# A change to a kernel

A Trainium2 kernel in raw Bass. Each change is traced through the code before it is run; then its result is given, and at the end why.

## The inputs

From the reference program:

~~~python
kernel_name = 'mk_seq_postln_d2_jaxref_r8_02b5e2'
~~~

The reference program's inputs, by name, type and shape:

~~~text
L0_attn_x: float32 [4, 256, 256]
L0_attn_wq: float32 [256, 256]
L0_attn_wk: float32 [256, 256]
L0_attn_wv: float32 [256, 256]
L0_attn_wo: float32 [256, 256]
L0_attn_fq1_w: float32 [16, 16]
L0_attn_fq1_b: float32 [16]
L0_attn_fq2_w: float32 [16, 16]
L0_attn_fq2_b: float32 [16]
L0_attn_fk1_w: float32 [16, 16]
L0_attn_fk1_b: float32 [16]
L0_attn_fk2_w: float32 [16, 16]
L0_attn_fk2_b: float32 [16]
L0_attn_norm_w: float32 [16]
L0_ffn_W_gate: float32 [16, 256]
L0_ffn_W_qkv: float32 [768, 256]
L1_attn_qkv_w: float32 [6144, 256]
L1_attn_out_w: float32 [256, 2048]
L1_attn_gate_w: float32 [2048, 256]
L1_attn_norm_w: float32 [2048]
L1_ffn_norm1_w: float32 [256]
L1_ffn_norm2_w: float32 [256]
L1_ffn_wq: float32 [256, 2048]
L1_ffn_wk: float32 [256, 512]
L1_ffn_wv: float32 [256, 512]
L1_ffn_wo: float32 [2048, 256]
L1_ffn_gate_w: float32 [256, 8]
L1_ffn_w1: float32 [8, 256, 512]
L1_ffn_w3: float32 [8, 256, 512]
L1_ffn_w2: float32 [8, 512, 256]
~~~

## The kernel

This version passes the check below. Parts that the changes do not touch are left out, as marked.

~~~python
from contextlib import ExitStack
import numpy as np
import concourse.bass as bass
from concourse import mybir
F32 = mybir.dt.float32
F32R = mybir.dt.float32r
BF16 = mybir.dt.bfloat16
ALU = mybir.AluOpType
ACT = mybir.ActivationFunctionType
X = mybir.AxisListType.X
P = 128
LEAD = 8
EPS = 1e-5
BATCH, SEQ, D = 4, 256, 256
TOK = BATCH * SEQ
NT = TOK // P
KD = D // P
TPB = SEQ // P
CAUSAL = 384
H0, HD0 = 16, 16
H1, HD1 = 32, 64
PAIRS = H1 // 2
# ... lines 23 to 34 left out
        self.ps = ctx.enter_context(nc.psum_tensor("ps", [P, 8, 512], F32))
# ... lines 36 to 64 left out
def need(eng, sem, value):
    if value > 0:
        eng.wait_ge(sem, value)
# ... lines 68 to 85 left out
def layer0_linear_attention(c):
    nc, ps = c.nc, c.ps
# ... lines 88 to 90 left out
    with ExitStack() as ctx:
        def sb(name, shape, dt=F32):
            return c.tile(ctx, "a_" + name, shape, dt)
# ... lines 94 to 107 left out
        s_m = sb("s_m", [P, 8, CAUSAL])
# ... lines 109 to 115 left out
        pe_sems = p_ps, map_ps, s_ps, pv_ps, o_turned, on_turned, wo_ps = c.sems(ctx, "a", "p_ps map_ps s_ps pv_ps o_turned on_turned wo_ps")
        dve_sems = x_split, w_hi, w_split, v_copied, qmap_ready, kmap_ready, sm_ready, sum_ready, var_ready, r_ready, on_ready, oT_ready, y_ready, bias_ready = c.sems(
            ctx, "a", "x_split w_hi w_split v_copied qmap_ready kmap_ready sm_ready sum_ready var_ready r_ready on_ready oT_ready y_ready bias_ready")
        act_sems = x_hi, p_ready, qrows_ready, second_q, second_k, o_ready, sq_ready, sd_ready = c.sems(
# ... lines 120 to 146 left out
        def _(dve):
# ... lines 148 to 167 left out
            with dve.Fori(0, BATCH // SLOTS) as i:
                def at(u):
                    return SLOTS * i + u
                def prepare(u):
                    dve.wait_ge(pv_ps, LEAD + QUADS * (SLOTS * i + u) - QUADS * SLOTS + QUADS)
                    dve.tensor_scalar(v_pad[:, u].rearrange("p t h r -> p (t h) r")[:, :, 0:HD0],
                                      v_all[:, bass.ds(at(u) * TPB, TPB), :].rearrange("p t (h d) -> p (t h) d", h=H0), 1.0, None, ALU.mult).then_inc(v_copied, 1)
                    dve.wait_ge(map_ps, LEAD + 2 * at(u) + 1)
                    for par in range(2):
                        dve.wait_ge(second_q, LEAD + 2 * at(u) + par + 1)
                        dve.wait_ge(qrows_ready, LEAD + 4 * at(u))
                        dve.scalar_tensor_tensor(q_par[:, par].rearrange("p k s -> p (k s)"), ps[:, 3, :], vecs[:, 0:1],
                                                 second[:, par].rearrange("p k s -> p (k s)"), ALU.add, ALU.mult).then_inc(qmap_ready, 1)
                    dve.wait_ge(map_ps, LEAD + 2 * at(u) + 2)
                    dve.wait_ge(second_k, LEAD + at(u) + 1)
                    dve.scalar_tensor_tensor(k_map[:].rearrange("p k s -> p (k s)"), ps[:, 5, :], vecs[:, 2:3],
                                             second[:, 2].rearrange("p k s -> p (k s)"), ALU.add, ALU.mult).then_inc(kmap_ready, 1)
                def masks(u, quad):
                    for h in range(4 * quad, 4 * quad + 4):
                        dve.wait_ge(s_ps, LEAD + H0 * at(u) + h + 1)
                        dve.wait_ge(pv_ps, LEAD + QUADS * at(u) + quad - 1)
                        dve.tensor_tensor(s_m[:, h % 8, :], ps[:, 3 + h % 4, 0:CAUSAL], c.tri, ALU.mult).then_inc(sm_ready, 1)
                def moments(u):
                    dve.wait_ge(sq_ready, LEAD + TPB * (at(u) + 1))
                    dve.tensor_reduce(stat[:, 0, :], o_sq[:].rearrange("p t (h d) -> p (t h) d", h=H0), X, ALU.add).then_inc(sum_ready, 1)
                    dve.wait_ge(sum_ready, LEAD + at(u) + 1)
                    dve.tensor_scalar(stat[:, 1, :], stat[:, 0, :], 1.0 / HD0, EPS, ALU.mult, ALU.add).then_inc(var_ready, 1)
                def scale(u):
# ... lines 196 to 204 left out
                def add(u):
                    dve.wait_ge(wo_ps, LEAD + at(u) + 1)
                    dve.tensor_tensor(c.y[:, bass.ds(at(u) * TPB, TPB), :], ps[:, 2, :].rearrange("p (t d) -> p t d", t=TPB),
                                      c.x[:, bass.ds(at(u) * TPB, TPB), :], ALU.add).then_inc(y_ready, 1)
# ... lines 209 to 225 left out
        def _(act):
            give_lead(act, act_sems)
            for n in range(2):
                half = slice(n * 512, (n + 1) * 512)
                act.wait_ge((x_in, x_in_2)[n], 16)
                act.activation(c.xTh[:, :, half], c.xT[:, :, half], ACT.Copy).then_inc(x_hi, 1)
            for n in range(12):
# ... lines 233 to 238 left out
                act.activation(dst, ps[:, n % 8, :], ACT.Copy).then_inc(p_ready, 1)
            act.wait_ge(bias_ready, LEAD + 2)
            act.wait_ge(zeroed, 3)
            with act.Fori(0, BATCH // SLOTS) as i:
                def prepare(u):
                    act.wait_ge(map_ps, LEAD + 2 * (SLOTS * i + u) + 1)
                    act.wait_ge(kmap_ready, LEAD + SLOTS * i + u)
                    for par in range(2):
                        act.activation(second[:, par].rearrange("p k s -> p (k s)"), ps[:, 4, :], ACT.Identity, bias=par_bias[:, par:par + 1],
                                       scale=c.parity[:, par:par + 1]).then_inc(second_q, 1)
# ... lines 249 to 251 left out
                    for g in range(4):
                        rows = slice(32 * g, 32 * g + 32)
                        act.activation(q_rows[rows, 2 * g:2 * g + 2].rearrange("p h k s -> p (h k s)"), q_par[rows].rearrange("p h k s -> p (h k s)"),
                                       ACT.Copy).then_inc(qrows_ready, 1)
                def outputs(u):
                    for half in range(2):
                        act.wait_ge(pv_ps, LEAD + QUADS * (SLOTS * i + u) + 2 * half + 2)
                        act.wait_ge(o_turned, LEAD + TPB * (SLOTS * i + u))
                        act.activation(o_sb[:, half, :], ps[:, 7 * half, :], ACT.Copy).then_inc(o_ready, 1)
                def squares(u):
                    for t in range(TPB):
                        act.wait_ge(o_turned, LEAD + TPB * (SLOTS * i + u) + t + 1)
                        act.wait_ge(sum_ready, LEAD + SLOTS * i + u)
                        act.activation(o_sq[:, t, :].rearrange("p (h d) -> p h d", h=H0), ps[:, 1 + t, :].rearrange("p (h r) -> p h r", h=H0)[:, :, 0:HD0],
                                       ACT.Square).then_inc(sq_ready, 1)
# ... lines 267 to 278 left out
        def _(pe):
# ... lines 280 to 301 left out
            with pe.Fori(0, BATCH // SLOTS) as i:
                def at(u):
                    return SLOTS * i + u
                def prepare(u):
                    pe.wait_ge(sm_ready, LEAD + H0 * at(u))
# ... lines 307 to 312 left out
                def scores(u, quad):
                    if quad == 0:
                        pe.wait_ge(kmap_ready, LEAD + at(u) + 1)
                    pe.wait_ge(qrows_ready, LEAD + 4 * at(u) + (2 if quad == 0 else 4))
                    for h in range(4 * quad, 4 * quad + 4):
                        m, q = h // 8, q_rows[:, h % 8, h // 8, :]
                        bank = ps[:, 3 + h % 4, :]
                        if h >= 4:
                            pe.wait_ge(sm_ready, LEAD + H0 * at(u) + h - 3)
                        pe.matmul(bank[:, 0:SEQ], k_map[:, m, 0:P], q, start=True, stop=True)
                        pe.matmul(bank[:, SEQ:CAUSAL], k_map[:, m, P:SEQ], q[:, P:SEQ], start=True, stop=True).then_inc(s_ps, 1)
                def values(u, quad):
                    if quad == 0:
                        pe.wait_ge(v_copied, LEAD + at(u) + 1)
                    if quad % 2 == 0:
                        pe.wait_ge(o_ready, LEAD + 2 * at(u) + quad // 2 - 1)
                    pe.wait_ge(sm_ready, LEAD + H0 * at(u) + 4 * quad + 4)
                    out = ps[:, 7 * (quad // 2), quad % 2 * SEQ:(quad % 2 + 1) * SEQ]
                    for q in range(4):
                        h = 4 * quad + q
                        pe.matmul(out[PAD * q:PAD * (q + 1), :], v_pad[:, u, 0, h, :], s_m[:, h % 8, 0:SEQ], start=True, stop=False)
                    for q in range(4):
                        h = 4 * quad + q
                        mm = pe.matmul(out[PAD * q:PAD * (q + 1), P:SEQ], v_pad[:, u, 1, h, :], s_m[:, h % 8, SEQ:CAUSAL], start=False, stop=True)
                    mm.then_inc(pv_ps, 1)
# ... lines 338 to 344 left out
                def turn_back(u):
                    pe.wait_ge(on_ready, LEAD + TPB * (at(u) + 1))
# ... lines 347 to 381 left out
def normalise(c, tag, src, dst, rms=False, turned=None, weight=None, store=False, following=None, rms_too=None):
    nc, ps = c.nc, c.ps
    with ExitStack() as ctx:
        def sb(name, shape, dt=F32):
            return c.tile(ctx, f"{tag}_{name}", shape, dt)
# ... lines 387 to 417 left out
        def _(dve):
            if rms:
                dve.wait_ge(stat_done, so["stat_done"] + NT)
                dve.tensor_scalar(var[:], sd[:], 1.0 / D, EPS, ALU.mult, ALU.add).then_inc(var_ready, 1)
            else:
# ... lines 423 to 428 left out
                dve.tensor_scalar(var[:], mv[:, :, 1], EPS, None, ALU.add).then_inc(var_ready, 1)
# ... lines 430 to 432 left out
            if rms_too is not None:
# ... lines 434 to 438 left out
                dve.tensor_scalar(rstd2[:], var[:], EPS, None, ALU.add).then_inc(var_ready, 1)
# ... lines 440 to 451 left out
            if turned in ("split", "both"):
                for n in range(4):
                    half, k = n // 2, n % 2
                    dve.wait_ge(hi_ready, so["hi_ready"] + n + 1)
                    cols = slice(half * 512, (half + 1) * 512)
                    if weight is None:
                        dve.tensor_tensor(c.xTl[:, k, cols], ps[:, n, :], c.xTh[:, k, cols].bitcast(F32), ALU.subtract).then_inc(lo_ready, 1)
# ... lines 459 to 462 left out
        def _(act):
            if rms:
                for t in range(NT):
                    if t >= 1:
                        act.wait_ge(stat_done, so["stat_done"] + t)
                    act.activation(junk[:], src[:, t, :], ACT.Square, accum_out=sd[:, t:t + 1]).then_inc(stat_done, 1)
# ... lines 469 to 477 left out
            for n in range(4 if turned else 0):
# ... lines 479 to 483 left out
                if weight is None:
                    act.activation(to, ps[:, n, :], ACT.Copy).then_inc(hi_ready, 1)
                else:
                    act.activation(to, ps[:, n, :], ACT.Copy, scale=wcol[:, k:k + 1]).then_inc(hi_ready, 1)
# ... lines 488 to 505 left out
def layer0_gated_attention(c, following):
    nc, ps = c.nc, c.ps
# ... lines 508 to 512 left out
    with ExitStack() as ctx:
        def sb(name, shape, dt=F32):
            return c.tile(ctx, "g_" + name, shape, dt)
        wh, wl = c.wh_gated, c.wl_gated
        z_T = sb("z_T", [H0, TOK])
        gate = sb("gate", [P, 6, NT, H0])
# ... lines 519 to 535 left out
        pe_sems = z_ps, lg_ps, kv_ps, q_ps, kT_ps, s_ps, t_ps, pv_ps, o_turned = c.sems(
# ... lines 537 to 556 left out
        def _(dve):
            give_lead(dve, dve_sems)
            link = Chain(dve, chain, LEAD)
            z, e, cand, one_hot, top_hot, eq = (gate[:, n] for n in range(6))
# ... lines 561 to 566 left out
            dve.tensor_tensor(z, logits, wide(nmax), ALU.add).then_inc(z_ready, 1)
            dve.wait_ge(e_ready, LEAD + 1)
            dve.tensor_reduce(esum, e, X, ALU.add)
# ... lines 570 to 573 left out
            link(dve.scalar_tensor_tensor(cand, eq, -16.0, c.iota.unsqueeze(1).broadcast_to((P, NT, H0)), ALU.mult, ALU.add))
# ... lines 575 to 578 left out
            for t in range(NT):
# ... lines 580 to 584 left out
                dve.tensor_reduce(v_pad[:, t, 0:HD0], picked[:, 1].rearrange("p h d -> p d h"), X, ALU.add)
                link(dve.tensor_reduce(k_tok[:, t, :], picked[:, 0].rearrange("p h d -> p d h"), X, ALU.add))
# ... lines 587 to 590 left out
            for n in range(4):
                half, par = n // 2, n % 2
                dve.wait_ge(kT_ps, LEAD + n + 1)
                for g in range(2, 4) if half else ():
                    rows = slice(32 * g, 32 * g + 32)
                    dve.tensor_copy(k_rows[rows, 2 * g + par, half * 512:(half + 1) * 512], ps[rows, 1 + n, :]).then_inc(kT_copied, 1)
            with dve.Fori(0, BATCH // SLOTS) as i:
                dve.wait_ge(pv_ps, LEAD + QUADS * i)
                for u in range(SLOTS):
                    s = SLOTS * i + u
                    dve.tensor_scalar(q_T[:, u], q_all[:, :, bass.ds(s * SEQ, SEQ)], 1.0, None, ALU.mult)
                    dve.tensor_scalar(v_seq[:, u], v_pad[:, bass.ds(s * TPB, TPB), :], 1.0, None, ALU.mult).then_inc(copied, 1)
                for n in range(ITEMS + 9):
                    if n < ITEMS:
# ... lines 605 to 607 left out
                        dve.tensor_reduce(neg_max[:, n % 4, 1:2], ps[:, n % 3, P:CAUSAL], X, ALU.max, negate=True).then_inc(nm_ready, 1)
                    m = n - 3
                    if 0 <= m < ITEMS:
                        dve.wait_ge(t_ps, LEAD + ITEMS * i + m + 1)
                        dve.wait_ge(pv_ps, LEAD + QUADS * i + m // 4 - 1)
                        dve.tensor_copy(probsT[:, m % 8, :], ps[:, 3 + m % 2, 0:CAUSAL]).then_inc(pT_ready, 1)
                    for u in range(SLOTS):
                        for t, at in enumerate((22, 24)):
                            if n == H0 * u + at:
                                seq = TPB * (SLOTS * i + u) + t
# ... lines 618 to 624 left out
                                dve.tensor_tensor(c.y[:, tile, :], o_tok[:, t].rearrange("p h d -> p (h d)").unsqueeze(1), c.x[:, tile, :], ALU.add)
        @block.scalar
        def _(act):
            give_lead(act, act_sems)
            for n in range(2):
                act.wait_ge(z_ps, LEAD + n + 1)
                act.activation(z_T[:, n * 512:(n + 1) * 512], ps[0:H0, 5 + n, :], ACT.Copy).then_inc(z_copied, 1)
            act.wait_ge(z_ready, LEAD + 1)
            act.activation(gate[:, 1], gate[:, 0], ACT.Exp).then_inc(e_ready, 1)
            for n in range(4):
                act.wait_ge(q_ps, LEAD + n + 1)
                act.activation(q_all[:, n // 2, n % 2 * 512:(n % 2 + 1) * 512], ps[:, 1 + n, :], ACT.Copy, scale=float(HD0) ** -0.5).then_inc(q_ready, 1)
            act.wait_ge(padded, LEAD + 4)
            for n in range(4):
                half, par = n // 2, n % 2
                act.wait_ge(kT_ps, LEAD + n + 1)
                for g in range(2 if half else 4):
                    rows = slice(32 * g, 32 * g + 32)
                    act.activation(k_rows[rows, 2 * g + par, half * 512:(half + 1) * 512], ps[rows, 1 + n, :], ACT.Copy).then_inc(kT_ready, 1)
            with act.Fori(0, BATCH // SLOTS) as i:
                act.activation(table[:], c.iota[:, 0:1], ACT.Exp)
                for n in range(ITEMS + 5):
                    if n < ITEMS:
                        act.wait_ge(nm_ready, LEAD + ITEMS * i + n + 1)
                        act.wait_ge(t_ps, LEAD + ITEMS * i + n - 3)
                        for b, cols in enumerate((slice(0, P), slice(P, CAUSAL))):
                            ex = act.activation(probs[:, n % 4, cols], ps[:, n % 3, cols], ACT.Exp, bias=neg_max[:, n % 4, b:b + 1])
                        ex.then_inc(p_ready, 1)
                    for u in range(SLOTS):
                        for half, at in enumerate((12, 20)):
                            if n == H0 * u + at:
                                act.wait_ge(pv_ps, LEAD + QUADS * i + 4 * u + 2 * half + 2)
                                act.wait_ge(o_turned, LEAD + TPB * (SLOTS * i + u))
                                act.activation(o_sb[:, half, :], ps[:, 6 + half, :], ACT.Copy).then_inc(o_ready, 1)
        @block.tensor
        def _(pe):
            give_lead(pe, pe_sems)
            for n in range(2):
                half = slice(n * 512, (n + 1) * 512)
                split_product(pe, ps[0:H0, 5 + n, :], lambda k: wh[:, k, QKV:], lambda k: wl[:, k, QKV:],
                              lambda k: c.xTh[:, k, half], lambda k: c.xTl[:, k, half], range(KD)).then_inc(z_ps, 1)
            for n in range(4):
# ... lines 667 to 671 left out
                m, half = n // 2, slice(n % 2 * 512, (n % 2 + 1) * 512)
                split_product(pe, ps[:, 1 + n, :], lambda k: wh[:, k, m * P:(m + 1) * P], lambda k: wl[:, k, m * P:(m + 1) * P],
                              lambda k: c.xTh[:, k, half], lambda k: c.xTl[:, k, half], range(KD)).then_inc(q_ps, 1)
            for t in range(NT):
                tok = slice(t * P, (t + 1) * P)
# ... lines 677 to 694 left out
            with pe.Fori(0, BATCH // SLOTS) as i:
                def scores(n):
                    u, h = n // H0, n % H0
                    m, rows = h // 8, k_rows[:, h % 8, :]
                    bank = ps[:, n % 3, :]
                    if h == 0:
                        pe.wait_ge(copied, LEAD + SLOTS * i + u + 1)
                    pe.wait_ge(p_ready, LEAD + ITEMS * i + (n - 2 if n >= 3 else 0))
                    pe.matmul(bank[:, 0:CAUSAL], c.ident16[:], c.neg16[:], start=True, stop=False)
                    pe.matmul(bank[:, 0:P], q_T[:, u, m, 0:P], rows[:, bass.ds((SLOTS * i + u) * SEQ, P)], start=False, stop=False)
                    pe.matmul(bank[:, P:CAUSAL], q_T[:, u, m, P:SEQ], rows[:, bass.ds((SLOTS * i + u) * SEQ, SEQ)], start=False, stop=True).then_inc(s_ps, 1)
# ... lines 706 to 711 left out
                def values(quad):
                    u, j = quad // 4, quad % 4
                    pe.wait_ge(pT_ready, LEAD + ITEMS * i + 4 * quad + 4)
                    if j % 2 == 0:
                        pe.wait_ge(o_ready, LEAD + 2 * (SLOTS * i + u) + j // 2 - 1)
                    out = ps[:, 6 + j // 2, j % 2 * SEQ:(j % 2 + 1) * SEQ]
                    for q in range(4):
                        pe.matmul(out[PAD * q:PAD * (q + 1), :], v_seq[:, u, 0, :], probsT[:, (4 * quad + q) % 8, 0:SEQ], start=True, stop=False)
                    for q in range(4):
                        mm = pe.matmul(out[PAD * q:PAD * (q + 1), P:SEQ], v_seq[:, u, 1, :], probsT[:, (4 * quad + q) % 8, SEQ:CAUSAL],
                                       start=False, stop=True)
                    mm.then_inc(pv_ps, 1)
                def turn_outputs(u, t):
                    pe.wait_ge(o_ready, LEAD + 2 * (SLOTS * i + u) + 2)
                    pe.wait_ge(o_scaled, LEAD + TPB * (SLOTS * i + u) + t)
# ... lines 727 to 730 left out
                for n in range(ITEMS + 9):
                    if n < ITEMS:
                        scores(n)
                    if 2 <= n < ITEMS + 2:
                        turn(n - 2)
                    if n >= 7 and (n - 7) % 4 == 0 and (n - 7) // 4 < QUADS:
                        values((n - 7) // 4)
# ... lines 738 to 740 left out
class DecayWeights:
    PROJ = KD * 4 * P
    def __init__(self, c, ctx):
        def sb(name, shape, dt=F32):
            return c.tile(ctx, "d_" + name, shape, dt)
# ... lines 746 to 757 left out
        self.qk_high, self.qk_split, self.g_high, self.g_split, self.v_high, self.v_split, self.o_scaled, self.o_high, self.o_split = c.sems(
            ctx, "d", "qk_high qk_split g_high g_split v_high v_split o_scaled o_high o_split")
    def projections(self, tile, cols):
        return tile.rearrange("p (k n) -> p k n", k=KD)[:, :, cols]
    def load_qk(self, sp, n):
        cols = slice(0, 2 * P)
        source = self.projections(self.c.dram["w_decay"][n % PAIRS][:, 0:self.PROJ], cols)
        sp.dma_start(self.projections(self.stage[:, 0:self.PROJ], cols), source).then_inc(self.qk_in, 16)
    def load_g(self, sp, n):
        cols = slice(2 * P, 3 * P)
        source = self.projections(self.c.dram["w_decay"][n % PAIRS][:, 0:self.PROJ], cols)
        sp.dma_start(self.projections(self.stage[:, 0:self.PROJ], cols), source).then_inc(self.g_in, 16)
    def load_v(self, sp, n):
        for j in range(2):
            source = self.projections(self.c.dram["w_decay"][(2 * n + j) % PAIRS][:, 0:self.PROJ], slice(3 * P, 4 * P))
            sp.dma_start(self.stage_v[:, :, j, :], source).then_inc(self.v_in, 16)
    def load_o(self, sp, n):
        sp.dma_start(self.stage[:, self.PROJ:], self.c.dram["w_decay"][n % PAIRS][:, self.PROJ:]).then_inc(self.o_in, 16)
    def split_qk(self, pool, n):
        qk = self.projections(self.stage[:, 0:self.PROJ], slice(0, 2 * P))
        wh, wl = self.wh[:, :, 0:2 * P], self.wl[:, :, 0:2 * P]
        pool.wait_ge(self.qk_in, 16 * (n + 1))
        pool.tensor_tensor(wh, qk, self.nought[:].unsqueeze(1).broadcast_to((P, KD, 2 * P)), ALU.add).then_inc(self.qk_high, 1)
        pool.wait_ge(self.qk_high, n + 1)
        pool.tensor_tensor(wl, qk, wh.bitcast(F32), ALU.subtract).then_inc(self.qk_split, 1)
    def split_g(self, pool, n):
        g = self.projections(self.stage[:, 0:self.PROJ], slice(2 * P, 3 * P))
        wh, wl = self.wh[:, :, 2 * P:], self.wl[:, :, 2 * P:]
        pool.wait_ge(self.g_in, 16 * (n + 1))
        pool.tensor_tensor(wh, g, self.nought[:].unsqueeze(1).broadcast_to((P, KD, P)), ALU.add).then_inc(self.g_high, 1)
        pool.wait_ge(self.g_high, n + 1)
        pool.tensor_tensor(wl, g, wh.bitcast(F32), ALU.subtract).then_inc(self.g_split, 1)
    def split_v(self, pool, n):
        stage, wh, wl = (t[:].rearrange("p k j n -> p (k j n)") for t in (self.stage_v, self.wvh, self.wvl))
        pool.wait_ge(self.v_in, 32 * (n + 1))
        pool.tensor_tensor(wh, stage, self.nought[:].broadcast_to((P, KD * 2 * P)), ALU.add).then_inc(self.v_high, 1)
        pool.wait_ge(self.v_high, n + 1)
        pool.tensor_tensor(wl, stage, wh.bitcast(F32), ALU.subtract).then_inc(self.v_split, 1)
    def split_o(self, pool, n):
        wo, norm_w = self.stage[:, self.PROJ:self.PROJ + D], self.stage[:, self.PROJ + D:].broadcast_to((P, D))
        pool.wait_ge(self.o_in, 16 * (n + 1))
        pool.tensor_tensor(self.wo[:], wo, norm_w, ALU.mult).then_inc(self.o_scaled, 1)
        pool.wait_ge(self.o_scaled, n + 1)
        pool.tensor_tensor(self.wo_hi[:], self.wo[:], self.nought[:].broadcast_to((P, D)), ALU.add).then_inc(self.o_high, 1)
        pool.wait_ge(self.o_high, n + 1)
        pool.tensor_tensor(self.wo_lo[:], self.wo[:], self.wo_hi[:].bitcast(F32), ALU.subtract).then_inc(self.o_split, 1)
    def load(self, sp):
# ... lines 805 to 807 left out
        self.load_o(sp, 0)
    def prepare(self, pool):
# ... lines 810 to 814 left out
        self.split_o(pool, 0)
def layer1_decay_attention(c, pre, following):
    nc, ps = c.nc, c.ps
    HALF = TOK // 2
    STEPS = 2 * PAIRS
    with ExitStack() as ctx:
        def sb(name, shape, dt=F32):
            return c.tile(ctx, "d_" + name, shape, dt)
        wh, wl, wvh, wvl = pre.wh, pre.wl, pre.wvh, pre.wvl
        q_hi, q_lo = (w[:].rearrange("p k n -> p (k n)")[:, 0:HALF] for w in (c.wh_gated, c.wl_gated))
        k_hi, k_lo = (w[:].rearrange("p k n -> p (k n)")[:, HALF:HALF + 2 * P].rearrange("p (b n) -> p b n", b=2) for w in (c.wh_gated, c.wl_gated))
        decay = sb("decay", [P, 2, CAUSAL])
# ... lines 827 to 834 stand in the diff
        gated_hi = sb("gated_hi", [P, HALF], F32R)
        gated_lo = sb("gated_lo", [P, HALF], F32R)
        ones = sb("ones", [P, 1])
        stat = sb("stat", [P, 3, NT])
        first_keys = k_T[:].rearrange("p (b n) -> p b n", b=2)[:, :, 0:P]
        (decay_in,) = c.sems(ctx, "d", "decay_in")
        qk_ps, v_ps, g_ps, s_ps, pv_ps, op_ps, ss_ps = c.sems(ctx, "d", "qk_ps v_ps g_ps s_ps pv_ps op_ps ss_ps")
        sm_ready, og_ready, out_lo, qk_lo, var_ready, rs_ready = c.sems(ctx, "d", "sm_ready og_ready out_lo qk_lo var_ready rs_ready")
        qk_out, v_out, g_out, out_hi, qk_hi, sq_ready, acc_out, sd_ready = c.sems(ctx, "d", "qk_out v_out g_out out_hi qk_hi sq_ready acc_out sd_ready")
        sq_added, zeros = c.sems(ctx, "d", "sq_added zeros")
        block = ctx.enter_context(nc.Block())
        GATE_OF, VALUES_OF = 7, 6
        @block.sync
        def _(sp):
            sp.dma_start(decay[:], c.dram["decay"][0]).then_inc(decay_in, 16)
            pre.load_qk(sp, 1)
            pre.load_g(sp, 1)
            pre.load_o(sp, 1)
            pre.load_v(sp, 1)
            for s in range(STEPS):
                if s + 1 < STEPS:
                    sp.wait_ge(sm_ready, 2 * s + 2)
                    sp.dma_start(decay[:], c.dram["decay"][(s + 1) % PAIRS]).then_inc(decay_in, 16)
                if s + 2 < STEPS:
                    sp.wait_ge(pre.qk_split, s + 2)
# ... lines 860 to 870 stand in the diff
            pool.memset(sq_sum[:], 0.0).then_inc(zeros, 1)
# ... lines 872 to 893 stand in the diff
                dve.wait_ge(qk_hi, 2 * s + 1)
                dve.tensor_tensor(q_lo, q_T[:], q_hi.bitcast(F32), ALU.subtract).then_inc(qk_lo, 1)
            def low_keys(s):
                dve.wait_ge(qk_hi, 2 * s + 2)
                dve.tensor_tensor(k_lo, first_keys, k_hi.bitcast(F32), ALU.subtract).then_inc(qk_lo, 1)
            def mask(s, b):
# ... lines 900 to 912 stand in the diff
                dve.tensor_tensor(gated_lo[:], gated[:], gated_hi[:].bitcast(F32), ALU.subtract).then_inc(out_lo, 1)
            def variance(half):
                cols = slice(4 * half, 4 * half + 4)
                dve.wait_ge(ss_ps, half + 1)
                dve.tensor_scalar(stat[:, 0, cols], ps[:, 3, 0:4], 1.0 / (H1 * HD1), EPS, ALU.mult, ALU.add).then_inc(var_ready, 1)
            def scale(half):
                cols = slice(4 * half, 4 * half + 4)
                dve.wait_ge(sd_ready, half + 1)
                dve.reciprocal(stat[:, 2, cols], stat[:, 1, cols]).then_inc(rs_ready, 1)
                dve.wait_ge(rs_ready, 2 * half + 1)
                dve.tensor_scalar(stat[:, 0, cols], stat[:, 2, cols], 0.5, None, ALU.mult).then_inc(rs_ready, 1)
                dve.wait_ge(rs_ready, 2 * half + 2)
# ... lines 925 to 941 stand in the diff
                        dve.scalar_tensor_tensor(c.y[:, t, :], c.y[:, t, :], stat[:, 0, t:t + 1], c.x[:, t, :], ALU.mult, ALU.add)
            variance(1)
            scale(1)
            dve.wait_ge(op_ps, STEPS)
            for t in range(4, NT):
                dve.scalar_tensor_tensor(c.y[:, t, :], ps[:, t // 2 % 2, t % 2 * D:(t % 2 + 1) * D], stat[:, 0, t:t + 1], c.x[:, t, :], ALU.mult, ALU.add)
        @block.scalar
        def _(act):
            def queries(s):
                act.wait_ge(qk_ps, 2 * s + 1)
                act.activation(q_T[:], ps[:, 2, :], ACT.Silu).then_inc(qk_out, 1)
                act.wait_ge(qk_out, 2 * s + 1)
                act.activation(q_hi, q_T[:], ACT.Copy).then_inc(qk_hi, 1)
            def keys(s):
                act.wait_ge(qk_ps, 2 * s + 2)
                act.activation(k_T[:], ps[:, 4, :], ACT.Silu).then_inc(qk_out, 1)
                act.wait_ge(qk_out, 2 * s + 2)
                act.activation(k_hi, first_keys, ACT.Copy).then_inc(qk_hi, 1)
            def root(half):
                cols = slice(4 * half, 4 * half + 4)
                act.wait_ge(var_ready, half + 1)
                act.activation(stat[:, 1, cols], stat[:, 0, cols], ACT.Sqrt).then_inc(sd_ready, 1)
            def values_of(n):
# ... lines 965 to 991 stand in the diff
        def _(pe):
            def tokens(s):
                half = s // PAIRS
                return slice(half * HALF, (half + 1) * HALF)
            def clear():
                for bank in range(2):
                    pe.matmul(ps[:, bank, :], c.warm16[:, 0:P], c.warm16[:], start=True, stop=False, skip_group_check=True)
            def project_in(s, cols, bank):
                return split_product(pe, ps[:, bank, :], lambda k: wh[:, k, cols], lambda k: wl[:, k, cols],
# ... lines 1001 to 1006 stand in the diff
                pe.wait_ge(pre.v_split, n + 1)
                first = tokens(2 * n).start
                for b in range(2):
                    for t in (2 * b, 2 * b + 1):
                        cols = slice(first + t * P, first + (t + 1) * P)
                        mm = split_product(pe, ps[:, 3 + 2 * b, t % 2 * D:(t % 2 + 1) * D], lambda k: c.xTh[:, k, cols], lambda k: c.xTl[:, k, cols],
                                           lambda k: wvh[:, k].rearrange("p j n -> p (j n)"), lambda k: wvl[:, k].rearrange("p j n -> p (j n)"), range(KD))
                    mm.then_inc(v_ps, 1)
            def gates_in(s):
                pe.wait_ge(pre.g_split, s + 1)
# ... lines 1017 to 1026 stand in the diff
                    for n, (k, q) in enumerate(((k_hi, q_lo), (k_lo, q_hi), (k_hi, q_hi))):
                        for bank, rows in heads:
                            pe.matmul(bank[:, 0:SEQ], k[rows, b, :], q[rows, queries], start=(n == 0), stop=(n == 2))
                    for bank, rows in heads:
                        mm = pe.matmul(bank[:, SEQ:CAUSAL], k_T[rows, late], q_T[rows, late], start=True, stop=True)
# ... lines 1032 to 1044 stand in the diff
                for o, ws, ready in ((gated_hi, (pre.wo_lo, pre.wo_hi), out_hi), (gated_lo, (pre.wo_hi,), out_lo)):
                    pe.wait_ge(ready, s + 1)
                    for t in range(4):
                        for w in ws:
                            mm = pe.matmul(ps[:, t // 2, t % 2 * D:(t % 2 + 1) * D], o[:, t * P:(t + 1) * P], w[:], start=False, stop=False, skip_group_check=True)
                mm.then_inc(op_ps, 1)
            def squares(half):
                pe.wait_ge(sq_added, PAIRS * (half + 1))
                pe.wait_ge(zeros, 2)
                for t in range(4):
                    mm = pe.matmul(ps[:, 3, t:t + 1], sq_sum[:, (4 * half + t) * P:(4 * half + t + 1) * P], ones[:], start=True, stop=True)
# ... lines 1056 to 1076 stand in the diff
        def sb(name, shape, dt=F32):
            return c.tile(ctx, "e_" + name, shape, dt)
        self.stage = sb("stage", [P, 1 + GROUP, KD, P])
        self.wh = sb("wh", [P, 1 + GROUP, KD, P], F32R)
        self.wl = sb("wl", [P, 1 + GROUP, KD, P], F32R)
        self.wv = sb("wv", [P, KD, HKV * P])
        self.wvh = sb("wvh", [P, KD, HKV * P], F32R)
        self.wvl = sb("wvl", [P, KD, HKV * P], F32R)
        self.rope = sb("rope", [P, 4, 512])
        self.loaded, self.tables_in, self.hi = c.sems(ctx, "e", "loaded tables_in hi")
# ... lines 1087 to 1101 left out
def layer1_grouped_attention(c, pre, spent):
    nc, ps = c.nc, c.ps
    PIECES = 1 + GROUP
    with ExitStack() as ctx:
        def sb(name, shape, dt=F32):
            return c.tile(ctx, "e_" + name, shape, dt)
# ... lines 1108 to 1120 left out
        probs = sb("probs", [P, 4, CAUSAL])
        probsT = sb("probsT", [P, 2, CAUSAL])
# ... lines 1123 to 1126 left out
        pe_sems = proj_ps, v_ps, s_ps, t_ps, pv_ps, wo_ps = c.sems(ctx, "e", "proj_ps v_ps s_ps t_ps pv_ps wo_ps")
# ... lines 1128 to 1155 left out
        def half_of(key):
            return slice(key[1] % 2 * 512, (key[1] % 2 + 1) * 512)
# ... lines 1158 to 1167 left out
        def _(pool):
            give_lead(pool, pool_sems)
            def rotate(key, count, slot):
                pool.wait_ge(turned_ps, count)
                dst = k_T[:, half_of(key)] if key[0] == "k" else q_T[:, key[1] // 2 % 2, half_of(key)]
                pool.tensor_tensor(dst, by_cos[:, slot, :], by_sin[:, slot, :], ALU.add).then_inc(roped, 1)
            for n, key in enumerate(first):
                rotate(key, LEAD + n + 1, n % 2)
            with pool.Fori(0, HKV) as g:
                for t in range(ITEMS + 2):
                    if 1 <= t <= ITEMS:
# ... lines 1179 to 1181 left out
                        pool.tensor_tensor(probs[:, u % 4, P:CAUSAL], probs[:, u % 4, P:CAUSAL], rsum[:, u % 4, 1:2].broadcast_to((P, SEQ)), ALU.mult).then_inc(pn_ready, 1)
# ... lines 1183 to 1188 left out
        def _(dve):
# ... lines 1190 to 1208 left out
            with dve.Fori(0, HKV) as g:
                for t in range(ITEMS + 3):
                    if t < ITEMS:
# ... lines 1212 to 1215 left out
                        dve.tensor_reduce(neg_max[:, t % 4, 1:2], bank[:, P:CAUSAL], X, ALU.max, negate=True).then_inc(nm_ready, 1)
# ... lines 1217 to 1221 left out
                    if t == 1:
                        dve.wait_ge(pv_ps, LEAD + ITEMS * g)
# ... lines 1224 to 1227 left out
                    if 2 <= t < ITEMS + 2 and t not in project_at:
                        u = t - 2
                        dve.wait_ge(t_ps, LEAD + ITEMS * g + u + 1)
                        dve.wait_ge(pv_ps, LEAD + ITEMS * g + u - 1)
                        dve.tensor_copy(probsT[:, u % 2, :], ps[:, 6, 0:CAUSAL]).then_inc(pT_ready, 1)
# ... lines 1233 to 1250 left out
            for bank in range(4):
                dve.tensor_tensor(c.y[:, 2 * bank:2 * bank + 2, :], ps[:, bank, :].rearrange("p (t d) -> p t d", t=2),
                                  c.x[:, 2 * bank:2 * bank + 2, :], ALU.add)
        @block.scalar
        def _(act):
            give_lead(act, act_sems)
            for t in range(NT):
                act.wait_ge(v_ps, LEAD + t + 1)
                act.activation(v_all[:, t, :], ps[:, 6 + t % 2, :], ACT.Copy).then_inc(v_ready, 1)
            with act.Fori(0, HKV) as g:
                act.activation(table[:], c.iota[:, 0:1], ACT.Exp)
                for t in range(ITEMS + 3):
                    if t < ITEMS:
# ... lines 1264 to 1266 left out
                        for b, cols in enumerate((slice(0, P), slice(P, CAUSAL))):
                            act.activation(probs[:, t % 4, cols], bank[:, cols], ACT.Exp, bias=neg_max[:, t % 4, b:b + 1],
                                           accum_out=sums[:, t % 4, b:b + 1]).then_inc(p_ready, 1)
                    if t >= 2 and t in project_at:
                        u = t - 2
                        act.wait_ge(t_ps, LEAD + ITEMS * g + u + 1)
                        act.wait_ge(pv_ps, LEAD + ITEMS * g + u - 1)
                        act.activation(probsT[:, u % 2, :], ps[:, 6, 0:CAUSAL], ACT.Copy).then_inc(pT_ready, 1)
                    if t >= 3:
                        u = t - 3
                        act.wait_ge(pv_ps, LEAD + ITEMS * g + u + 1)
                        act.wait_ge(wo_ps, LEAD + ITEMS * g + u - 1)
                        act.activation(o_hi[:, u % 2, :], ps[:, 7, 0:SEQ], ACT.Copy).then_inc(o_high, 1)
        @block.tensor
        def _(pe):
# ... lines 1282 to 1287 left out
            def project_v(t):
                if t >= 2:
                    pe.wait_ge(v_ready, LEAD + t - 1)
                tok = slice(t * P, (t + 1) * P)
# ... lines 1292 to 1308 left out
            with pe.Fori(0, HKV) as g:
                for t in range(ITEMS + 4):
                    if t < ITEMS:
# ... lines 1312 to 1317 left out
                        pe.matmul(bank[:, 0:CAUSAL], c.ident16[:], c.neg16[:], start=True, stop=False)
                        pe.matmul(bank[:, 0:P], q[:, 0:P], keys[:, 0:P], start=False, stop=False)
                        pe.matmul(bank[:, P:CAUSAL], q[:, P:SEQ], keys, start=False, stop=True).then_inc(s_ps, 1)
# ... lines 1321 to 1325 left out
                    if t >= 4:
# ... lines 1327 to 1329 left out
                        for o, ws, ready in ((o_hi, (wo_lo, wo_hi), o_high), (o_lo, (wo_hi,), o_low)):
                            pe.wait_ge(ready, LEAD + ITEMS * g + u + 1)
                            for h in range(TPB):
# ... lines 1333 to 1343 left out
                    if 3 <= t < ITEMS + 3:
# ... lines 1345 to 1350 left out
                        pe.matmul(out, v[:, TPB * b, :], s[:, 0:SEQ], start=True, stop=False)
                        pe.matmul(out[:, P:SEQ], v[:, TPB * b + 1, :], s[:, SEQ:CAUSAL], start=False, stop=True).then_inc(pv_ps, 1)
# ... lines 1353 to 1358 left out
        def sb(name, shape, dt=F32):
            return c.tile(ctx, "f_" + name, shape, dt)
# ... lines 1361 to 1382 left out
def layer1_experts(c, pre):
    nc, ps = c.nc, c.ps
    W1, W3, W2, WC = pre.W1, pre.W3, pre.W2, pre.WC
    FT = FF // P
    PARTS = (slice(W1, W3), slice(W3, W2), slice(W2, WC))
    GATHERS = 4
    with ExitStack() as ctx:
        def sb(name, shape, dt=F32):
            return c.tile(ctx, "f_" + name, shape, dt)
# ... lines 1392 to 1397 left out
        earlier = sb("earlier", [P, EXPERTS + 1, EXPERTS])
# ... lines 1399 to 1473 left out
        def _(dve):
# ... lines 1475 to 1495 left out
            dve.tensor_tensor(hot16[:].rearrange("p (t e) -> p t e", e=EXPERTS), hot1, hot2, ALU.add).then_inc(hot_ready, 1)
# ... lines 1497 to 1520 left out
            def weight_low(j, part):
                dve.wait_ge(w_high, 3 * j + part + 1)
                cols = PARTS[part]
                dve.tensor_tensor(wl[j % 2][:, cols], stage[j % 2][:, cols], wh[j % 2][:, cols].bitcast(F32), ALU.subtract).then_inc(w_split, 1)
# ... lines 1525 to 1529 left out
            def gate(n):
# ... lines 1531 to 1565 left out
            for g in range(GATHERS):
# ... lines 1567 to 1579 left out
                dve.tensor_scalar(var[:, two], mv[:, two, 1], EPS, None, ALU.add).then_inc(var_ready, 1)
# ... lines 1581 to 1586 left out
        def _(act):
            for n in range(2):
                act.wait_ge(z_ps, n + 1)
                act.activation(z_T[:, n * 512:(n + 1) * 512], ps[0:EXPERTS, n, :], ACT.Copy).then_inc(z_copied, 1)
# ... lines 1591 to 1593 left out
            def weight_high(j, part):
# ... lines 1595 to 1599 left out
                act.activation(wh[j % 2][:, PARTS[part]], stage[j % 2][:, PARTS[part]], ACT.Copy).then_inc(w_high, 1)
            def row_high(j):
                act.wait_ge(t_ps, j + 1)
                need(act, b_ps, 2 * (j - 1))
                for k in range(KD):
                    act.activation(xh[:, j % 2, k, :], ps[:, 6 + j % 2, k * TILE:(k + 1) * TILE], ACT.Copy, scale=pre.wcol[:, k:k + 1]).then_inc(x_high, 1)
# ... lines 1606 to 1609 left out
            def hidden_high(n):
# ... lines 1611 to 1613 left out
                act.activation(hidh[:, j % 2, 2 * g:2 * g + 2, :].rearrange("p f t -> p (f t)"), hid[:, n % 2, :], ACT.Copy).then_inc(hi_ready, 1)
# ... lines 1615 to 1694 left out
def build(nc, dram, out):
    with ExitStack() as ctx:
# ... lines 1697 to 1699 left out
        with ExitStack() as held:
            decay = DecayWeights(c, held)
# ... lines 1702 to 1790 left out
~~~

## The check

Each version is built for the chip and then run in the instruction-level simulator with its race detector on. The run must end, and the outputs must be finite and agree with the reference within bounds. A version can fail by a data race, a semaphore race, a deadlock, NaN or inf, wrong values, a read of memory that it has not written, or a refusal by the build. The simulator fills memory that was never written with NaN and refuses most reads of bytes that still belong to an earlier tile.

## Change 1, to the kernel above

~~~diff
--- before.py
+++ after.py
@@ -827,8 +827,8 @@
         q_T = sb("q_T", [P, HALF])
         k_T = sb("k_T", [P, HALF])
         v = sb("v", [P, 4, 2, P])
-        gate = sb("gate", [P, HALF])
-        s_m = sb("s_m", [P, 4, CAUSAL])
+        gate = sb("gate", [P, 2, HALF])
+        s_m = sb("s_m", [P, 2, 4, CAUSAL])
         sq = sb("sq", [P, HALF])
         sq_sum = sb("sq_sum", [P, TOK])
         gated = sb("gated", [P, HALF])
@@ -860,11 +860,12 @@
                     pre.load_qk(sp, s + 2)
                     sp.wait_ge(pre.g_split, s + 2)
                     pre.load_g(sp, s + 2)
-                    sp.wait_ge(pre.o_split, s + 2)
-                    pre.load_o(sp, s + 2)
-                if s % 2 == 1 and s + 3 < STEPS:
+                if s % 2 == 0 and s + 4 < STEPS:
                     sp.wait_ge(pre.v_split, s // 2 + 2)
                     pre.load_v(sp, s // 2 + 2)
+                if 1 <= s < STEPS - 1:
+                    sp.wait_ge(pre.o_split, s + 1)
+                    pre.load_o(sp, s + 1)
         @block.gpsimd
         def _(pool):
             pool.memset(ones[:], 1.0).then_inc(zeros, 1)
@@ -872,22 +873,23 @@
             pool.wait_ge(zeros, 2)
             pool.wait_ge(qk_ps, 2)
             pre.split_qk(pool, 1)
-            for s in range(STEPS):
+            for s in range(STEPS + 1):
                 if s + 1 < STEPS:
                     pool.wait_ge(g_ps, s + 1)
                     pre.split_g(pool, s + 1)
                 if s + 2 < STEPS:
                     pool.wait_ge(qk_ps, 2 * s + 4)
                     pre.split_qk(pool, s + 2)
-                if s + 1 < STEPS:
-                    pool.wait_ge(op_ps, s + 1)
-                    pre.split_o(pool, s + 1)
                 if s % 2 == 0 and s + 2 < STEPS:
                     pool.wait_ge(v_ps, s + 2)
                     pre.split_v(pool, s // 2 + 1)
-                cols = slice(s // PAIRS * HALF, (s // PAIRS + 1) * HALF)
-                pool.wait_ge(sq_ready, s + 1)
-                pool.tensor_tensor(sq_sum[:, cols], sq_sum[:, cols], sq[:], ALU.add).then_inc(sq_added, 1)
+                if s >= 1:
+                    cols = slice((s - 1) // PAIRS * HALF, ((s - 1) // PAIRS + 1) * HALF)
+                    pool.wait_ge(sq_ready, s)
+                    pool.tensor_tensor(sq_sum[:, cols], sq_sum[:, cols], sq[:], ALU.add).then_inc(sq_added, 1)
+                if 1 <= s < STEPS:
+                    pool.wait_ge(op_ps, s)
+                    pre.split_o(pool, s)
         @block.vector
         def _(dve):
             def low_queries(s):
@@ -900,13 +902,13 @@
                 dve.wait_ge(s_ps, 2 * s + b + 1)
                 if b == 0:
                     dve.wait_ge(decay_in, 16 * (s + 1))
-                    need(dve, pv_ps, s)
-                dve.tensor_tensor(s_m[:, 2 * b:2 * b + 2, :], ps[:, 2 + 2 * b:4 + 2 * b, 0:CAUSAL], decay[:], ALU.mult).then_inc(sm_ready, 1)
+                    need(dve, pv_ps, s - 1)
+                dve.tensor_tensor(s_m[:, s % 2, 2 * b:2 * b + 2, :], ps[:, 2 + 2 * b:4 + 2 * b, 0:CAUSAL], decay[:], ALU.mult).then_inc(sm_ready, 1)
             def gate_out(s):
                 dve.wait_ge(pv_ps, s + 1)
                 dve.wait_ge(g_out, s + 1)
                 need(dve, out_hi, s)
-                dve.scalar_tensor_tensor(gated[:], gate[:], 1.0, ps[:, VALUES_OF, :], ALU.add, ALU.mult).then_inc(og_ready, 1)
+                dve.scalar_tensor_tensor(gated[:], gate[:, s % 2, :], 1.0, ps[:, VALUES_OF, :], ALU.add, ALU.mult).then_inc(og_ready, 1)
             def low_out(s):
                 dve.wait_ge(out_hi, s + 1)
                 need(dve, op_ps, s)
@@ -925,17 +927,20 @@
             following.split(dve)
             low_queries(0)
             low_keys(0)
-            for s in range(STEPS):
-                mask(s, 0)
-                mask(s, 1)
-                gate_out(s)
-                if s == PAIRS + 2:
+            for s in range(STEPS + 1):
+                if s < STEPS:
+                    mask(s, 0)
+                    mask(s, 1)
+                if s >= 1:
+                    gate_out(s - 1)
+                if s == PAIRS + 1:
                     variance(0)
-                low_out(s)
+                if s >= 1:
+                    low_out(s - 1)
                 if s + 1 < STEPS:
                     low_queries(s + 1)
                     low_keys(s + 1)
-                if s == PAIRS + 2:
+                if s == PAIRS + 1:
                     scale(0)
                     dve.wait_ge(acc_out, 2)
                     for t in range(4):
@@ -965,27 +970,33 @@
                 for b in range(2):
                     act.wait_ge(v_ps, 2 * n + b + 1)
                     act.activation(v[:, 2 * b:2 * b + 2].rearrange("p t j d -> p (t j d)"), ps[:, 3 + 2 * b, :], ACT.Silu).then_inc(v_out, 1)
+            def high_out(s):
+                act.wait_ge(og_ready, s + 1)
+                need(act, op_ps, s)
+                act.activation(gated_hi[:], gated[:], ACT.Copy).then_inc(out_hi, 1)
+            def squares(s):
+                need(act, sq_added, s)
+                act.activation(sq[:], ps[:, VALUES_OF, :], ACT.Square).then_inc(sq_ready, 1)
             queries(0)
             keys(0)
-            values_of(0)
-            for s in range(STEPS):
-                if s == PAIRS:
+            for s in range(STEPS + 1):
+                if s == PAIRS + 1:
                     act.wait_ge(op_ps, PAIRS)
                     for bank in range(2):
                         act.activation(c.y[:, 2 * bank:2 * bank + 2, :].rearrange("p t d -> p (t d)"), ps[:, bank, :], ACT.Copy).then_inc(acc_out, 1)
-                act.wait_ge(g_ps, s + 1)
-                act.activation(gate[:], ps[:, GATE_OF, :], ACT.Tanh, scale=0.5).then_inc(g_out, 1)
-                act.wait_ge(og_ready, s + 1)
-                need(act, op_ps, s)
-                act.activation(gated_hi[:], gated[:], ACT.Copy).then_inc(out_hi, 1)
+                if s >= 1:
+                    high_out(s - 1)
+                if s < STEPS:
+                    act.wait_ge(g_ps, s + 1)
+                    act.activation(gate[:, s % 2, :], ps[:, GATE_OF, :], ACT.Tanh, scale=0.5).then_inc(g_out, 1)
                 if s + 1 < STEPS:
                     queries(s + 1)
                     keys(s + 1)
-                    if s % 2 == 1:
-                        values_of(s // 2 + 1)
-                need(act, sq_added, s)
-                act.activation(sq[:], ps[:, VALUES_OF, :], ACT.Square).then_inc(sq_ready, 1)
-                if s == PAIRS + 2:
+                if s >= 1:
+                    squares(s - 1)
+                if s % 2 == 0 and s < STEPS:
+                    values_of(s // 2)
+                if s == PAIRS + 1:
                     root(0)
             root(1)
         @block.tensor
@@ -1001,6 +1012,7 @@
                                      lambda k: c.xTh[:, k, tokens(s)], lambda k: c.xTl[:, k, tokens(s)], range(KD))
             def queries_keys(s):
                 pe.wait_ge(pre.qk_split, s + 1)
+                need(pe, sm_ready, 2 * s)
                 project_in(s, slice(0, P), 2).then_inc(qk_ps, 1)
                 project_in(s, slice(P, 2 * P), 4).then_inc(qk_ps, 1)
             def values_in(n):
@@ -1017,10 +1029,10 @@
                 need(pe, g_out, s)
                 project_in(s, slice(2 * P, 3 * P), GATE_OF).then_inc(g_ps, 1)
             def scores(s):
-                if s == PAIRS + 3:
+                if s == PAIRS + 2:
                     pe.wait_ge(var_ready, 1)
                 pe.wait_ge(qk_lo, 2 * s + 2)
-                pe.wait_ge(v_out, 2 * (s // 2) + 2)
+                need(pe, v_out, 2 * ((s + 1) // 2))
                 for b in range(2):
                     heads = [(ps[:, 2 + 2 * b + h, :], slice(h * HD1, (h + 1) * HD1)) for h in range(2)]
                     queries, late = slice(b * SEQ, (b + 1) * SEQ), slice(b * SEQ + P, (b + 1) * SEQ)
@@ -1032,13 +1044,14 @@
                     mm.then_inc(s_ps, 1)
             def values(s):
                 need(pe, sq_ready, s)
+                pe.wait_ge(v_out, 2 * (s // 2) + 2)
                 for b in range(2):
                     pe.wait_ge(sm_ready, 2 * s + b + 1)
                     outs = [ps[r:r + HD1, VALUES_OF, b * SEQ:(b + 1) * SEQ] for r in (0, HD1)]
                     for n, out in enumerate(outs):
-                        pe.matmul(out, v[:, TPB * b, s % 2, n * HD1:(n + 1) * HD1], s_m[:, 2 * b + n, 0:SEQ], start=True, stop=False)
+                        pe.matmul(out, v[:, TPB * b, s % 2, n * HD1:(n + 1) * HD1], s_m[:, s % 2, 2 * b + n, 0:SEQ], start=True, stop=False)
                     for n, out in enumerate(outs):
-                        mm = pe.matmul(out[:, P:SEQ], v[:, TPB * b + 1, s % 2, n * HD1:(n + 1) * HD1], s_m[:, 2 * b + n, SEQ:CAUSAL], start=False, stop=True)
+                        mm = pe.matmul(out[:, P:SEQ], v[:, TPB * b + 1, s % 2, n * HD1:(n + 1) * HD1], s_m[:, s % 2, 2 * b + n, SEQ:CAUSAL], start=False, stop=True)
                 mm.then_inc(pv_ps, 1)
             def project_out(s):
                 pe.wait_ge(pre.o_split, s + 1)
@@ -1056,21 +1069,24 @@
                 mm.then_inc(ss_ps, 1)
             clear()
             queries_keys(0)
-            values_in(0)
-            for s in range(STEPS):
-                scores(s)
-                gates_in(s)
-                values(s)
-                if s == PAIRS + 2:
+            for s in range(STEPS + 1):
+                if s < STEPS:
+                    scores(s)
+                if s >= 1:
+                    values(s - 1)
+                if s < STEPS:
+                    gates_in(s)
+                if s == PAIRS + 1:
                     squares(0)
                 if s + 1 < STEPS:
                     queries_keys(s + 1)
-                    if s % 2 == 1:
-                        values_in(s // 2 + 1)
-                if s == PAIRS:
+                if s % 2 == 0 and s < STEPS:
+                    values_in(s // 2)
+                if s == PAIRS + 1:
                     pe.wait_ge(acc_out, 2)
                     clear()
-                project_out(s)
+                if s >= 1:
+                    project_out(s - 1)
             squares(1)
 class GroupedWeights:
     def __init__(self, c, ctx):
~~~

### Trace

1. The hunks, in order.
   - Tiles: `gate` becomes [P, 2, HALF] and `s_m` becomes [P, 2, 4, CAUSAL].
   - SP: `load_o(s+1)` waits `o_split` s+1 for 1 <= s < STEPS-1. `load_v(s//2+2)` moves to even s.
   - Pool: STEPS+1 trips. The `sq_sum` add lags one step, and `split_o(s)` moves to the end.
   - DVE: `mask` writes slot s%2 and waits `pv_ps` s-1. `gate_out`/`low_out` lag one step, and `variance(0)`/`scale(0)` move to trip PAIRS+1.
   - ACT: `high_out` and `squares` lag. `values_of(s//2)` runs at the end of even trips, and `gate` uses slot s%2.
   - PE: `queries_keys` gains `need(pe, sm_ready, 2 * s)`. `scores` waits `v_out` 2*((s+1)//2), and `values` takes its own `v_out` wait.
   - PE trip order: `scores(s)`, `values(s-1)`, `gates_in(s)`, `squares(0)` at s = 17, `queries_keys(s+1)`, `values_in`, `project_out(s-1)`.

   Here PAIRS = 16 and STEPS = 32. PSUM banks: 0-1 output sums, 2-5 scores (q in 2, k in 4, v in 3 and 5), 6 values, 7 gate, 3 also `squares`.

2. Does `s_m` keep its slot long enough? `mask(s, 0)` waits `pv_ps` s-1, meaning `values(s-2)` is complete, and that step read slot s%2. At s = 0 and 1 `need` skips; at s = 2 it waits 1. `values(s-1)` waits `sm_ready` 2(s-1)+b+1 before it reads. The slots agree on both sides. Closed.

3. Does `gate` hold? ACT writes slot s%2 after `high_out(s-1)` waited `og_ready` s, so `gate_out(s-2)` has finished with that slot. `gate_out(s-1)` reads the other slot, guarded by `g_out` s. Bank 7 is rewritten by `gates_in(s)` only after `need(pe, g_out, s)`. Closed.

4. Can v be overwritten early, having one buffer? `values(2n-1)` reads group n-1 on PE in trip 2n, ahead of `values_in(n)`. `values_of(n)` waits `v_ps` 2n+1. The Trainium skill's TensorE page states that matmuls start and complete in program order, so the increment implies those reads ended. `values(2n)` waits `v_out` 2n+2. Order is kept.

5. Do banks 2-5 pass safely between users? `queries_keys(s+1)` waits `sm_ready` 2s+2, so both masks of step s have read banks 2-5 before q and k go into 2 and 4. `values_in(s//2)` follows it into banks 3 and 5. Then `scores(2n+1)` waits `v_out` 2n+2, so ACT has drained 3 and 5; `qk_lo` 2s+2 implies that ACT drained 2 and 4. These paths close on the new `need`, and that makes its position in the trip matter.

6. Weights and loads. At s = 0 SP waits `v_split` 2 for `load_v(2)`; the last is s = 26, `load_v(15)`. Pool's last `split_v` is s = 28, n = 15, and PE's last `values_in` is s = 30, n = 15. `load_o(s+1)` waits `o_split` s+1, given by `split_o(s)`; s runs 1 to 30, so n = 2 to 31, with n = 1 loaded at the start. `split_o(s)` waits `op_ps` s, the end of `project_out(s-1)`. The counts match.

7. Could the lagged order deadlock? PE trip s needs `qk_split` s+2 from Pool trip s-1, whose `qk_in` comes from SP trip s-1. SP trip s-2 ends on `o_split` s-1, met by Pool trip s-2 after `op_ps` s-2 from PE trip s-2. `values(s-1)` needs `sq_ready` s-1, from ACT trip s-1. ACT trip s needs `og_ready` s, from DVE trip s after `pv_ps` s, from PE trip s. Trip 32 only drains. At trip 17 `squares(0)` needs `sq_added` 16 from Pool trip 16, which follows ACT trip 16. No cycle appears.

8. Bank 6: `gate_out(s-1)` reads it on DVE, and `squares(s-1)` on ACT comes after `high_out(s-1)` waited `og_ready` s. `values(s)` waits `sq_ready` s. All users are serial. Banks 0-1 at trip 17: ACT waits `op_ps` 16 and copies; PE waits `acc_out` 2 before `clear()` and `project_out(16)`. Closed.

9. Bank 3 at trip 17: who has finished with it when `squares(0)` writes `ps[:, 3, t:t + 1]`? `scores(17)` with b = 0, h = 1 writes `ps[:, 3, :]`. `mask(17, 0)` reads `ps[:, 2:4, 0:CAUSAL]`, columns 0-3 of bank 3 included, and raises `sm_ready` to 35. In the old order `values(s)` stood before `squares(0)` with its wait for `sm_ready` 2s+2, which held PE until both masks of the current step were done.

10. Now the PE waits between `scores(17)` and `squares(0)`: `values(16)` waits `sq_ready` 16, `v_out` 18 and `sm_ready` 33 and 34, the masks of step 16. `gates_in(17)` waits `g_split` 18 and `g_out` 17. `squares(0)` waits `sq_added` 16 and `zeros` 2. The wait for `sm_ready` 36 stands in `queries_keys(18)`, after `squares(0)`.

11. Might another wait imply mask 17 indirectly? `sq_added` 16 comes from Pool trip 16: it passed `g_ps` 17, `qk_ps` 36, `v_ps` 18 and `sq_ready` 16, and its `qk_in` came through SP trip 16, which waited `sm_ready` 34. `g_split` 18 is `split_g(17)` in the same Pool trip. `g_out` 17 is the tanh of step 16. None reaches `sm_ready` 35. `mask(17, 0)` itself waits only `s_ps` 35, `decay_in` 288 and `pv_ps` 16, so it may run late, for instance on the decay DMA.

12. So the PE write of bank 3 and the DVE read of the same columns are unordered. If PE wins, columns 0-3 of that head's scores are replaced. If they overlap, this is the TensorE-write against VectorE-read pair on one bank and quadrant that the Trainium skill's PSUM page lists as a collision. `variance(0)` does not help: it waits `ss_ps` after the masks on DVE, while the write precedes it. `squares(1)` is safe, because `values(31)` waited `sm_ready` 64.

13. Weighing: the new slots, loads and lagged counts hold. The SBUF growth is 8 KiB per partition and the total cannot be formed from the printed lines. The one fault found is the missing order on bank 3 at trip 17. Data may come out right when DVE is quick, but no ordering exists on any schedule, so the race detector should be the first to object.

Verdict before the run: it fails with a data race (chance of passing: 8 in 100).

### Result

The version failed with a data race.

~~~text
PsumBankConflict: PSUM bank conflict (core 0): PE WRITE(ps) and the earlier DVE READ(ps) both use PSUM bank 3, partitions 0-31, and nothing orders them: the earlier instruction is DVE instruction #574 and engine PE is only synchronized with DVE instructions through #573.
Prior Instruction I-4329 : DVE TensorTensor wait:S[d_pv_ps]>=16 out=[dt.float32@d_s_m_set+1536:[[3072, 128], [1, 768]]] in=[dt.float32@ps_set+1024:[[4096, 128], [512, 2], [1, 384]], dt.float32@d_decay_set:[[768, 128], [1, 768]]] op=AluOpType.mult  update:S[d_sm_ready]++1
Current Instruction I-6550 :  PE Matmult wait:S[d_zeros]>=2 out=[dt.float32@ps_set+1536:[[4096, 128], [1, 1]]] in=[dt.float32@d_ones_set:[[1, 128], [1, 1]], dt.float32@d_sq_sum_set:[[1024, 128], [1, 128]]] start_tensor_calc=True stop_tensor_calc=True tile_size=(128, 128) tile_position=(0, 0) 
~~~

## Trying a fix

Steps 9 to 12 found it: DVE instruction #574, with `d_pv_ps` >= 16 and output offset 1536, is `mask(17, 0)`; PE's I-6550 is the first matmul of `squares(0)`. PE needs `sm_ready` 35 before that write, two counts per step plus one.

~~~diff
--- before.py
+++ after.py
@@ -1078,4 +1078,5 @@
                     gates_in(s)
                 if s == PAIRS + 1:
+                    pe.wait_ge(sm_ready, 2 * s + 1)
                     squares(0)
                 if s + 1 < STEPS:
~~~

At trip 17 the wait is for 35, reached when `mask(17, 0)` has read bank 3. That mask needs only the earlier `scores(17)`, `pv_ps` 16 and a decay load freed by `sm_ready` 34, so no cycle arises. `scores(18)` still waits `var_ready` 1 before reusing the bank, and `squares(1)` is already covered by `sm_ready` 64. No space is added. The remaining risk is a later fault that this conflict hid. Chance of passing: 90 in 100.

The patched version passed the check.

The pass confirms that this wait orders bank 3 in the simulator and that the check finds no second fault behind it; the patched version was not run on a chip. It cures the fault with the smallest count that covers `mask(17, 0)`. It gives up any overlap of `squares(0)` with that mask. Placing `squares(0)` after `queries_keys(18)`, which waits for 36, would also order it.

## Why change 1 failed

The last reader of a PSUM bank must be ordered before the next writer on another engine that uses the same quadrant of that bank. Before the change, `values(s)` stood ahead of `squares(0)`, and its `sm_ready` waits covered both masks of the current step. With `values(s - 1)` there they cover the previous step's.

The Trainium skill's PSUM page lists a TensorE write and a VectorE read of one bank and quadrant at once as a collision that can return wrong data.

The trace in hindsight. The verdict before the run was right. Steps 9 to 11 decided it: they followed bank 3 through trip 17 and found no path from the current step's first mask to the `squares` write.

Step 7 rests partly on left-out lines, since `DecayWeights.load` and `prepare` are not printed in full. The pass of the patched version settles, for the simulator, the doubts over deadlock, slots and space.

To carry over. When a software-pipelining change lags a stage by one step, check each later access of a shared PSUM bank or buffer that relied on a semaphore wait inside that stage: the wait now covers accesses only up to the previous step.
